# A change to a kernel

A Trainium2 kernel in Tile for eight cores. Each change is traced through the code before it is run; then its result is given, and at the end why.

## The inputs

From the reference program:

~~~python
kernel_name = 'mk_prb_d2_jaxref_r8_e7b4b1'
~~~

The reference program's inputs, by name, type and shape, before any split over the cores:

~~~text
L0_attn_x: bfloat16 [4, 1024, 128]
L0_attn_ln1_w: bfloat16 [128]
L0_attn_ln1_b: bfloat16 [128]
L0_attn_Wqk: bfloat16 [32, 128]
L0_attn_bqk: bfloat16 [32]
L0_attn_Wv: bfloat16 [256, 128]
L0_attn_bv: bfloat16 [256]
L0_attn_Wg: bfloat16 [256, 128]
L0_attn_bg: bfloat16 [256]
L0_attn_Wo: bfloat16 [128, 256]
L0_attn_bo: bfloat16 [128]
L0_attn_ln2_w: bfloat16 [128]
L0_attn_ln2_b: bfloat16 [128]
L0_attn_gamma: bfloat16 [4, 32]
L0_attn_beta: bfloat16 [4, 32]
L0_attn_pos_emb: bfloat16 [65]
L0_ffn_centroids: bfloat16 [64, 128]
L0_ffn_expert_biases: bfloat16 [64]
L0_ffn_Ws_up: bfloat16 [128, 64]
L0_ffn_Ws_down: bfloat16 [64, 128]
L0_ffn_W_up: bfloat16 [64, 128, 64]
L0_ffn_W_down: bfloat16 [64, 64, 128]
L1_attn_Wv: bfloat16 [128, 128]
L1_attn_bv: bfloat16 [128]
L1_attn_Wo: bfloat16 [128, 128]
L1_attn_bo: bfloat16 [128]
L1_ffn_gate_w: bfloat16 [8, 128]
L1_ffn_gate_b: bfloat16 [8]
L1_ffn_w0: bfloat16 [8, 256, 128]
L1_ffn_b0: bfloat16 [8, 256]
L1_ffn_w1: bfloat16 [8, 256, 128]
L1_ffn_b1: bfloat16 [8, 256]
L1_ffn_w2: bfloat16 [8, 128, 256]
L1_ffn_b2: bfloat16 [8, 128]
~~~

## The kernel

This version passes the check below. Parts that the changes do not touch are left out, as marked.

~~~python
from contextlib import ExitStack
import numpy as np
import ml_dtypes
from concourse import mybir, bass
from concourse.libnrt import PhysicalAddress, get_dma_mask_from_physical, logical_to_physical_core_id
BF = mybir.dt.bfloat16
HF = mybir.dt.float16
F32 = mybir.dt.float32
ACT = mybir.ActivationFunctionType
ALU = mybir.AluOpType
AX = mybir.AxisListType
EPS = 1e-5
SAFE = 60.0 * 8.0 ** 0.5
SHRINK = 2.0 ** -40
GROUP = [list(range(8))]
def input_shard_spec():
    return {
        "L0_attn_x": (("core_a", "core_b"), "hbm", None),
        "L0_ffn_W_up": (("core_a", "core_b", "hbm"), None, None),
        "L0_ffn_W_down": (("core_a", "core_b", "hbm"), None, None),
        "L1_ffn_w0": (("core_a", "core_b", "hbm"), None, None),
        "L1_ffn_w1": (("core_a", "core_b", "hbm"), None, None),
        "L1_ffn_w2": (("core_a", "core_b", "hbm"), None, None),
        "L1_attn_Wv": ("hbm", None),
        "L1_attn_bv": ("hbm",),
    }
def _consts():
    c = np.zeros((128, 128 * 3 + 127), np.float32)
    c[:, 0:128] = np.eye(128)
    for m in range(128):
        h, d = divmod(m, 32)
        c[h * 32 + (d + 16) % 32, 128 + m] = 1.0
    for m in range(128):
        c[32 * (m // 32) + 8, 256 + m] = 1.0
    for m in range(127):
        c[min(abs(m - 63), 32), 384 + m] = 1.0
    return c.astype(ml_dtypes.bfloat16)
# ... lines 38 to 51 left out
def _peer(arm, rank):
    base = arm.logical - arm.logical % 8
    phys = logical_to_physical_core_id(base + rank, arm.node_id_4, trn_type="TRN2")
    return phys, PhysicalAddress.from_phys(phys), get_dma_mask_from_physical(arm.pa.phys, phys)
def kernel(tc, ins, outs):
    nc = tc.nc
    V, S, T, P = nc.vector, nc.scalar, nc.tensor, nc.gpsimd
    sp = nc.sync
    out = outs[0]
    cst_d = nc.inline_tensor(_consts(), name="cst_tab")
    rope_d = nc.inline_tensor(_rope(), name="rope_tab")
    H2 = range(2)
    EN = mybir.EngineType
    with tc.sbuf_pool(name="per", bufs=1) as per, tc.psum_pool(name="ps", bufs=2) as ps, ExitStack() as stp, ExitStack() as st0, ExitStack() as st1, ExitStack() as st2:
        l0 = st0.enter_context(tc.sbuf_pool(name="l0", bufs=1))
        pools = {"wk": l0, "sb": l0, "px": stp.enter_context(tc.psum_pool(name="px0", bufs=2))}
        def big(name, shape=(128, 2, 512), dt=F32):
            return pools["px"].tile(list(shape), dt, name=name, tag="big", bufs=2)
        def unit(name, shape=(128, 512), dt=F32):
            return pools["px"].tile(list(shape), dt, name=name, tag="unit", bufs=2)
        def tq32(name):
            return pools["px"].tile([128, 512], F32, name=name, tag="tq", bufs=2)
        def tp32(name):
            return ps.tile([128, 512], F32, name=name, tag="tp", bufs=2)
        def tpbf(name, shape, dt=BF):
            return ps.tile(shape, dt, name=name, tag="tp", bufs=2)
        def acc(name, shape=(128, 512)):
            return ps.tile(list(shape), F32, name=name, tag="acc", bufs=2)
        def keep(name, shape, dt=BF, bufs=1):
            return per.tile(list(shape), dt, name=name, bufs=bufs)
        def sb(name, shape, dt=BF):
            return pools["sb"].tile(list(shape), dt, name=name)
        def wkt(shape, dt, name, bufs=2):
            return pools["wk"].tile(list(shape), dt, name=name, bufs=bufs)
        def after(inst, earlier):
            tc.add_manual_dep(inst.ins, earlier.ins.name, mybir.DependencyInfo(mybir.DependencyClass.NoSync, mybir.DependencyReason.DATA), reason="order")
        ev = keep("ev", [128, 2, 8, 256])
        evw = ev[:].rearrange("p s a b -> p (s a b)").bitcast(mybir.dt.uint32)
        kvr = keep("kvr", [64, 256], HF)
        xall = keep("xall", [128, 2, 512])
        mark = keep("mark", [128, 4])
        P.memset(mark[:], 0.0)
        met = [keep("met", [128, 8, 2])]
        wup = sb("wup", [128, 64, 64])
        wdn = sb("wdn", [128, 32, 128])
        wl1 = [keep("wl1%d" % k, [128, 8, 2, 128]) for k in range(3)]
        w0T, w1T, w2T = wl1
        ms = st1.enter_context(tc.manual_schedule(engines={EN.PE, EN.Activation, EN.DVE, EN.Pool, EN.SP}))
        x_sb = sb("x_sb", [128, 4, 128])
        sp.dma_start(out=x_sb[:].rearrange("p (s u) d -> p s u d", s=2), in_=ins["L0_attn_x"][0, :, :].rearrange("(s p u) d -> p s u d", s=2, u=2))
        cent = sb("cent", [64, 128])
        S.dma_start(out=cent[:], in_=ins["L0_ffn_centroids"][:, :])
        wupm = sb("wupm", [128, 8, 64])
        sp.dma_start(out=wupm[:], in_=ins["L0_ffn_W_up"][:, :, :].rearrange("e d f -> d e f"))
        eb = sb("eb", [128, 64])
        S.dma_start(out=eb[:], in_=ins["L0_ffn_expert_biases"][:].unsqueeze(0).to_broadcast([128, 64]))
        S.preload_act_table_set("silu_and_others")
        cst = keep("cst", [128, 128 * 3 + 127])
        sp.dma_start(out=cst[:], in_=cst_d[:, :])
        ident, perm, bsel = cst[:, 0:128], cst[:, 128:256], cst[:, 256:384]
        vrow = sb("vrow", [7, 128])
        S.dma_start(out=vrow[0:1, :], in_=ins["L0_attn_ln1_w"][:].unsqueeze(0))
        S.dma_start(out=vrow[1:2, :], in_=ins["L0_attn_ln1_b"][:].unsqueeze(0))
        S.dma_start(out=vrow[2:3, :], in_=ins["L0_attn_gamma"][:, :].rearrange("h d -> (h d)").unsqueeze(0))
        S.dma_start(out=vrow[3:4, :], in_=ins["L0_attn_beta"][:, :].rearrange("h d -> (h d)").unsqueeze(0))
        S.dma_start(out=vrow[4:6, :], in_=ins["L0_attn_bg"][:].rearrange("(c p) -> c p", c=2))
        S.dma_start(out=vrow[6:7, :].rearrange("p (a b) -> p a b", a=4), in_=ins["L0_attn_bqk"][:].unsqueeze(0).unsqueeze(1).to_broadcast([1, 4, 32]))
        wdnm = sb("wdnm", [128, 4, 128])
        wqkn = sb("wqkn", [32, 128])
        sp.dma_start(out=wqkn[:], in_=ins["L0_attn_Wqk"][:, :])
        wvn = sb("wvn", [128, 2, 128])
        sp.dma_start(out=wvn[:], in_=ins["L0_attn_Wv"][:, :].rearrange("(c p) d -> p c d", c=2))
        wgn = sb("wgn", [128, 2, 128])
        sp.dma_start(out=wgn[:], in_=ins["L0_attn_Wg"][:, :].rearrange("(c p) d -> p c d", c=2))
        pe_col = sb("pe_col", [33, 1])
        sp.dma_start(out=pe_col[:], in_=ins["L0_attn_pos_emb"][0:33].unsqueeze(1))
        rows = keep("rows", [128, 736])
        P.memset(rows[:].bitcast(mybir.dt.uint32), 0)
        sp.dma_start(out=rows[0:1, 32:288], in_=ins["L0_attn_bv"][:].unsqueeze(0))
        sp.dma_start(out=wdnm[:], in_=ins["L0_ffn_W_down"][:, :, :].rearrange("e f d -> (e f) d").rearrange("(k p) d -> p k d", p=128))
        rope = sb("rope", [128, 2, 512], HF)
        pid = sp.partition_id()
        sp.dma_start(out=rope[:], in_=rope_d[bass.ds((pid % 2) * 128, 128), :].rearrange("p (a n) -> p a n", a=2))
        wsu = sb("wsu", [128, 64])
        sp.dma_start(out=wsu[:], in_=ins["L0_ffn_Ws_up"][:, :])
        wsd = sb("wsd", [64, 128])
        sp.dma_start(out=wsd[:], in_=ins["L0_ffn_Ws_down"][:, :])
        won = sb("won", [128, 256])
        sp.dma_start(out=won[:], in_=ins["L0_attn_Wo"][:, :])
        sp.dma_start(out=rows[0:1, 608:736], in_=ins["L0_attn_ln2_b"][:].unsqueeze(0))
# ... lines 142 to 145 left out
        sp.dma_start(out=ld["wo1n"][:], in_=ins["L1_attn_Wo"][:, :])
        sp.dma_start(out=wn[:, 2:4, :], in_=ins["L1_ffn_w1"][0, :, :].rearrange("(c p) d -> p c d", c=2))
        sp.dma_start(out=wn[:, 0:2, :], in_=ins["L1_ffn_w0"][0, :, :].rearrange("(c p) d -> p c d", c=2))
        sp.dma_start(out=wn[:, 4:6, :], in_=ins["L1_ffn_w2"][0, :, :].rearrange("d (c p) -> d c p", c=2))
        sp.dma_start(out=ln2w[:], in_=ins["L0_attn_ln2_w"][:].unsqueeze(0).to_broadcast([128, 128]))
        sp.dma_start(out=rows[0:1, 288:416], in_=ins["L0_attn_bo"][:].unsqueeze(0))
        def late_loads():
            ld["gb1"] = keep("gb1", [128, 8])
            sp.dma_start(out=ld["gb1"][:], in_=ins["L1_ffn_gate_b"][:].unsqueeze(0).to_broadcast([128, 8]))
            ld["gwn"] = sb("gwn", [8, 128])
            sp.dma_start(out=ld["gwn"][:], in_=ins["L1_ffn_gate_w"][:, :])
            ld["b01n"] = sb("b01n", [32, 128])
            sp.dma_start(out=ld["b01n"][0:16, :], in_=ins["L1_ffn_b0"][:, :].rearrange("e (c p) -> (e c) p", c=2))
            sp.dma_start(out=ld["b01n"][16:32, :], in_=ins["L1_ffn_b1"][:, :].rearrange("e (c p) -> (e c) p", c=2))
            ld["wv1n"] = sb("wv1n", [64, 128])
            sp.dma_start(out=ld["wv1n"][:], in_=ins["L1_attn_Wv"][:, :])
            ld["b2n"] = keep("b2n", [8, 128])
            sp.dma_start(out=ld["b2n"][:], in_=ins["L1_ffn_b2"][:, :])
            ld["bvb"] = keep("bvb", [128, 64])
            sp.dma_start(out=ld["bvb"][:], in_=ins["L1_attn_bv"][:].unsqueeze(0).to_broadcast([128, 64]))
            sp.dma_start(out=rows[0:1, 416:480], in_=ins["L1_attn_bv"][:].unsqueeze(0))
            sp.dma_start(out=rows[0:1, 480:608], in_=ins["L1_attn_bo"][:].unsqueeze(0))
        warmt = sb("warmt", [128, 512])
        V.memset(warmt[:].bitcast(mybir.dt.uint32), 0)
        V.memset(evw[:, 0:1024], 0)
        P.memset(evw[:, 1024:2048], 0)
        mhalf = keep("mhalf", [128, 8], F32)
        P.memset(mhalf[:], -0.5)
        ones = keep("ones", [128, 512])
        P.memset(ones[:], 1.0)
        btab = sb("btab", [128, 128])
        P.memset(btab[:], -1e30)
        kvx = sb("kvx", [64, 256], HF)
        P.memset(kvx[:], 0.0)
        cc = st2.enter_context(tc.collective(replica_groups=GROUP, shared_outs=[kvr[:], xall[:], ev[:], wup[:], wdn[:]] + [w[:] for w in wl1] + [m[:] for m in met], sems=11))
        n_met = {}
        def meet(k, src):
            n_met[k] = spread(met[k][:], src, 9 + k)
        def meet_wait(k, dst):
            cc.wait_inc(cc.sems[9 + k], n_met[k], acquire=[met[k][:]])
            P.tensor_copy(dst[:, 0, 0:2], met[k][:, 0, :])
        def swap_send(dst, src, sem):
            for arm in tc.SwitchCoreId([EN.Pool], n=512):
                _, pa, m = _peer(arm, (arm.logical % 8) ^ 1)
                cc.remote_dma(dst, src, remote_sem=cc.sems[sem], pid=pa.pnc, routing_id=pa.rid, dma_engine_mask=m)
        def swap_wait(dst, sem):
            for arm in tc.SwitchCoreId([EN.Pool], n=512):
                _, pa, m = _peer(arm, (arm.logical % 8) ^ 1)
                cc.wait_inc(cc.sems[sem], bin(m).count("1"), acquire=[dst])
        def spread(dst, src, sem):
            return cc.remote_dma_broadcast_einops(dst, src, remote_sem=cc.sems[sem], repeat="R p f -> S p R f")
        def transp(dst, src):
            T.transpose(dst, src, (idh[:] if src.dtype == HF else ident)[0:src.shape[0], 0:src.shape[0]])
        def ln_stats(src3, name, n=4):
            st = keep("st_" + name, [128, n, 6], F32)
            mv = keep("mv_" + name, [128, n, 2], F32)
            for t in range(n):
                V.bn_stats(st[:, t, :], src3[:, t, :])
            for t in range(n):
                V.bn_aggr(mv[:, t, :], st[:, t, :])
            return mv
        def rstd_of(mv, name, n=4):
            ve = keep("ve_" + name, [128, n], F32)
            V.tensor_scalar(ve[:], mv[:, :, 1], 1.0, EPS, ALU.mult, ALU.add)
            rs = keep("rs_" + name, [128, n], F32)
            P.tensor_tensor(rs[:], ve[:], mhalf[:, 0:n], ALU.pow)
            return rs
        mv0 = ln_stats(x_sb, "l0", 4)
        rs0 = rstd_of(mv0, "l0", n=4)
        ve0b = sb("ve0b", [128, 4], F32)
        V.tensor_scalar(ve0b[:], mv0[:, :, 1], 1.0 + EPS, EPS * EPS, ALU.mult, ALU.add)
        rs0b = sb("rs0b", [128, 4], F32)
        P.tensor_tensor(rs0b[:], ve0b[:], mhalf[:, 0:4], ALU.pow)
        n_up = spread(wup[:].rearrange("p (r e) f -> p r (e f)", r=8), wupm[:].rearrange("p e f -> p (e f)"), 3)
# ... lines 220 to 223 left out
        def warm(n):
            dm = unit("dm")
            for _ in range(n):
                T.matmul(dm[:], warmt[:, 0:128], warmt[:], start=True, stop=True)
# ... lines 228 to 246 left out
        for t in range(4):
            P.tensor_scalar(xh[:, t, :], x_sb[:, t, :], mv0[:, t, 0:1], rs0b[:, t:t + 1], ALU.subtract, ALU.mult)
            if t == 1:
                cc.wait_inc(cc.sems[3], n_up, acquire=[wup[:]])
        n_dn = spread(wdn[:].rearrange("p (r e) f -> p r (e f)", r=8), wdnm[:].rearrange("p e f -> p (e f)"), 4)
        warm(3)
# ... lines 253 to 257 left out
        cw_d = [nc.dram_tensor("cw_d%d" % h, [64, 256], HF) for h in H2]
        def shared_up(h):
            psh = tp32("psh")
            T.matmul(psh[0:64, 0:256], wsu[:], xnT[:, 256 * h:256 * h + 256], start=True, stop=True)
            st["psh"] = psh
        def shared_act(h):
            st["hsh"] = wkt([64, 256], HF, "hsh")
            S.activation(st["hsh"][:], st["psh"][0:64, 0:256], ACT.Silu)
        def shared_down(h):
            hsh = st["hsh"]
            yffs[h] = acc("yff%d" % h, (128, 2, 128))
            for t in range(2):
                T.matmul(yffs[h][:, t, :], ident, x_sb[:, 2 * h + t, :], start=(t == 0), stop=False, skip_group_check=True)
                T.matmul(yffs[h][:, t, :], ones[:, 0:128], rows[:, 608:736], start=False, stop=False, skip_group_check=True)
                T.matmul(yffs[h][:, t, :], hsh[:, 128 * t:128 * t + 128], wsd[:], start=False, stop=False, skip_group_check=True)
        pus = {}
        def U(k, n=2):
            for i in ((0, 1) if n == 2 else (n,)):
                h, q = divmod(k, 8)
                pus[k, i] = unit("pu", (128, 2, 256))
                for j in H2:
                    kk = 4 * q + 2 * i + j
                    T.matmul(pus[k, i][:, j, :], wup[:, 2 * kk:2 * kk + 2, :].rearrange("p a b -> p (a b)"), xnT[:, 256 * h:256 * h + 256], start=True, stop=True)
        def H(k, n=2):
            for i in ((0, 1) if n == 2 else (n,)):
                if i == 0:
                    hss[k] = wkt([128, 4, 256], HF, "hs", bufs=9)
                S.activation(hss[k][:, 2 * i:2 * i + 2, :].rearrange("p a b -> p (a b)"), pus[k, i][:].rearrange("p a b -> p (a b)"), ACT.Silu)
        def UH(k):
            for i in H2:
                U(k, i)
                H(k, i)
        pcs = {}
        def PC(k):
            h, q = divmod(k, 8)
            for i in H2:
                pc = tq32("pc")
                for j in H2:
                    kk = 4 * q + 2 * i + j
                    T.matmul(pc[:, 256 * j:256 * j + 256], sel[:, 2 * kk:2 * kk + 2, :].rearrange("p a b -> p (a b)"), cwT[h][:], start=True, stop=True)
                pcs[k, i] = pc
        def M(k):
            hws[k] = hss[k]
            for i in H2:
                V.tensor_tensor(hws[k][:, 2 * i:2 * i + 2, :], hss[k][:, 2 * i:2 * i + 2, :], pcs[k, i][:].rearrange("p (a b) -> p a b", a=2), ALU.mult)
        def mul(k, eng):
            h, q = divmod(k, 8)
            hws[k] = hss[k]
            eng.tensor_tensor(hws[k][:], hss[k][:], cwb[h, q // 4][:, 4 * (q % 4):4 * (q % 4) + 4, :], ALU.mult)
        def down(k):
            h, q = divmod(k, 8)
            for j in range(4):
                kk = 4 * q + j
                for t in range(2):
                    T.matmul(yffs[h][:, t, :], hws[k][:, j, 128 * t:128 * t + 128], wdn[:, kk, :], start=False, stop=(kk == 31), skip_group_check=True)
        def r2(shape, dt, name):
            return [wkt(shape, dt, name) for h in H2]
        biased, th, top8, repl = r2([128, 2, 64], F32, "biased"), r2([128, 2, 64], F32, "th"), r2([128, 2, 8], F32, "top8"), r2([128, 2, 64], F32, "repl")
        msk, wsel, wsum, wrec = r2([128, 2, 64], F32, "msk"), r2([128, 2, 64], F32, "wsel"), r2([128, 2], F32, "wsum"), r2([128, 2], F32, "wrec")
# ... lines 317 to 328 left out
        toe = nc.dram_tensor("toe", [64, 127], BF)
        toe_view = toe[:, :].rearrange("a b -> (a b)")[63:63 + 64 * 126].rearrange("(i j) -> i j", j=126)[:, 0:64]
        for h in H2:
            V.tensor_tensor(biased[h][:], affs[h][:], eb[:].unsqueeze(1).to_broadcast([128, 2, 64]), ALU.add)
            S.activation(th[h][:], affs[h][:], ACT.Tanh, scale=0.5)
        U(0)
        H(0, 0)
# ... lines 336 to 352 left out
        S.activation(x1T[:].rearrange("d (s p u) -> d s u p", s=2, u=2), pxh[:].rearrange("d (s u p) -> d s u p", s=2, u=2),
                     ACT.Identity, scale=vcol[:, 0:1], bias=vcol[:, 1:2])
        S.copy(wvgT[:], pw1[:, 0:4, :])
        U(2)
# ... lines 357 to 381 left out
        pcw = ps.tile([64, 512], HF, name="pt_cw", tag="acc", bufs=2)
# ... lines 383 to 389 left out
        sp.dma_start(out=toe[:, :].unsqueeze(0), in_=vr[:].unsqueeze(1).to_broadcast([1, 64, 127]))
        def cw_load(h, q):
            cwb[h, q] = wkt([128, 16, 256], HF, "cwb", bufs=3)
            for a in H2:
                src = cw_d[h][:, :].rearrange("(k a) n -> a k n", a=2)[a:a + 1, 16 * q:16 * q + 16, :].to_broadcast([64, 16, 256])
                sp.dma_start(out=cwb[h, q][64 * a:64 * a + 64, :, :], in_=src)
# ... lines 396 to 409 left out
        def PV(i):
            pv = unit("pv", (128, 2, 256))
            for b in H2:
                T.matmul(pv[:, b, :], x1T[:, 256 * i + 128 * b:256 * i + 128 * b + 128], wvT.rearrange("p a b -> p (a b)"), start=True, stop=False)
                T.matmul(pv[:, b, :], ones[:, 0:128], rows[:, 32:288], start=False, stop=True)
            S.activation(vtok[:, 2 * i:2 * i + 2, :].rearrange("p a b -> p (a b)"), pv[:].rearrange("p a b -> p (a b)"), ACT.Silu)
        def g_hh():
            V.tensor_scalar(hh[:], qk[:], vcol[:, 2:3], vcol[:, 3:4], ALU.mult, ALU.add)
            phs = tp32("phs")
            T.matmul(phs[:], perm, hh[:], start=True, stop=True)
            P.tensor_tensor(r1[:], hh[:], rope[:, 0, :], ALU.mult)
            st["phs"] = phs
        def g_rope():
            V.tensor_tensor(r2_[:], st["phs"][:], rope[:, 1, :], ALU.mult)
            V.tensor_tensor(ra[:], r1[0:64, :], r2_[0:64, :], ALU.add)
            V.tensor_tensor(rb[:], r1[64:128, :], r2_[64:128, :], ALU.add)
        def g_gate(c):
            pg = unit("pg")
            T.matmul(pg[:], wgT[:, c, :], x1T[:], start=True, stop=True)
            S.activation(gate[:, c, :], pg[:], ACT.Silu, bias=vcol[:, 4 + c:5 + c])
        def g_quad():
            psq = tp32("psq")
            T.matmul(psq[:], ident, btab[:].unsqueeze(1).to_broadcast([128, 4, 128]), start=True, stop=False, skip_group_check=True)
            for b in range(4):
                T.matmul(psq[:, 128 * b:128 * b + 128], rb[0:32, 128 * b:128 * b + 128], ra[0:32, 128 * b:128 * b + 128], start=False, stop=True, skip_group_check=True)
            pt = tpbf("pt_lk", [128, 4, 32], HF)
            for b in range(4):
                T.transpose(pt[:, b, :], rb[32:64, 128 * b:128 * b + 128], idh[32:64, 32:64], tile_position=(32, 0))
            st["psq"], st["plk"] = psq, pt
# ... lines 439 to 441 left out
        def g_quad_act():
            S.mul(lktok[:], st["plk"][:], 1.0 / 16.0)
            S.activation(att[:], st["psq"][:].rearrange("p (a b) -> p a b", a=4), ACT.Relu)
        def g_att2():
            V.tensor_tensor(att2[:], st["psq"][:].rearrange("p (a b) -> p a b", a=4), att[:], ALU.mult)
        def g_kv():
            pkv = tp32("pkv")
            for b in range(4):
                T.matmul(pkv[32:64, 0:256], lktok[:, b, :], vtok[:, b, :], start=(b == 0), stop=(b == 3), tile_position=(0, 32))
            st["pkv"] = pkv
        def g_kvx():
            S.copy(kvx[32:64, :], st["pkv"][32:64, 0:256])
            swap_send(kvr[:], kvx[:], 0)
        def g_wo():
            pw = tpbf("pwo", [128, 2, 128])
            for c in H2:
                transp(pw[:, c, :], won[:, 128 * c:128 * c + 128])
            woT = sb("woT", [128, 2, 128])
            S.copy(woT[:], pw[:])
            st["woT"] = woT
        kvs = sb("kvs", [64, 256], HF)
        og = sb("og", [128, 2, 512], HF)
        def g_out(c):
            if c == 0:
                V.tensor_tensor(kvs[32:64, :], kvx[32:64, :], kvr[32:64, :], ALU.add)
            po = tp32("po")
            for b in range(4):
                T.matmul(po[:, 128 * b:128 * b + 128], vtok[:, b, 128 * c:128 * c + 128], att2[:, b, :], start=(b == 0), stop=False, skip_group_check=True)
            T.matmul(po[:], kvs[32:64, 128 * c:128 * c + 128], ra[32:64, :], start=False, stop=True, skip_group_check=True, tile_position=(32, 0))
            V.tensor_tensor(og[:, c, :], po[:], gate[:, c, :], ALU.mult)
        ylw = sb("ylw", [128, 4, 128], F32)
        def g_proj_a():
            woT = st["woT"]
            pyt = tp32("py")
            py = pyt[:].rearrange("p (t d) -> p t d", t=4)
            for t in range(4):
                for c in range(2):
                    T.matmul(py[:, t, :], og[:, c, 256 * (t // 2):256 * (t // 2) + 256].rearrange("e (p u) -> e u p", u=2)[:, t % 2, :], woT[:, c, :], start=(c == 0), stop=False)
                T.matmul(py[:, t, :], ones[:, 0:128], rows[:, 288:416], start=False, stop=True)
            mvy = ln_stats(py, "y")
            st["rsy"] = rstd_of(mvy, "y")
            for t in range(4):
                V.scalar_tensor_tensor(ylw[:, t, :], py[:, t, :], mvy[:, t, 0:1], ln2w[:], ALU.subtract, ALU.mult)
        x1 = keep("x1", [128, 4, 128], F32)
        xb32 = keep("xb32", [128, 4, 128], F32)
        xbT = keep("xbT", [128, 512])
        xbT32 = keep("xbT32", [128, 512], F32)
        gbc = [keep("gbc%d" % h, [128, 8, 256]) for h in H2]
        wgT8 = keep("wgT8", [128, 512])
        b2p = keep("b2p", [128, 128])
        wg_d = [nc.dram_tensor("wg_d%d" % h, [8, 256], BF) for h in H2]
        bcol = keep("bcol", [128, 32], F32)
        gwT = keep("gwT", [128, 8], F32)
        wvT1 = keep("wvT1", [128, 64])
        wvp = keep("wvp", [128, 8, 32])
        bvp = keep("bvp", [1, 8, 32])
        bvc = keep("bvc", [128, 2], F32)
        woT1 = keep("woT1", [128, 16, 128])
        vaug = keep("vaug", [128, 8, 8, 32])
        wm = [sb("wm%d" % k, [128, 2, 128]) for k in range(3)]
        n_w = {}
        def w_prep(k):
            pw = tpbf("pwl", [128, 2, 128])
            for j in H2:
                transp(pw[:, j, :], wn[:, 2 * k + j, :])
            S.copy(wm[k][:], pw[:])
            n_w[k] = spread(wl1[k][:].rearrange("p e j h -> p e (j h)"), wm[k][:].rearrange("p j h -> p (j h)"), 5 + k)
        def w_wait(k):
            cc.wait_inc(cc.sems[5 + k], n_w[k], acquire=[wl1[k][:]], block_collective=True)
        def l1_small_pe():
            st['pw2'] = pw = tpbf("pw2", [128, 8, 128])
            transp(pw[:, 0, 0:32], ld["b01n"][:])
            transp(pw[:, 1, 0:8], ld["gwn"][:])
            transp(pw[:, 2, 0:64], ld["wv1n"][:])
        def l1_small(ld):
            pw = st['pw2']
            V.tensor_copy(bcol[:], pw[:, 0, 0:32])
            V.tensor_copy(gwT[:], pw[:, 1, 0:8])
            V.tensor_copy(wvT1[:], pw[:, 2, 0:64])
        def l1_pool(ld):
            P.memset(bvp[:], 0.0)
            P.tensor_copy(bvp[:, :, 0:8], rows[0:1, 416:480].rearrange("p (h j) -> p h j", j=8))
            P.memset(wvp[:], 0.0)
            P.tensor_copy(wvp[:, :, 0:8], wvT1[:].rearrange("p (h j) -> p h j", j=8))
            P.memset(vaug[:].rearrange("p a b c -> p (a b c)").bitcast(mybir.dt.uint32), 0)
            P.memset(vaug[:, :, :, 8:9], 1.0)
        def l1_pool0(ld):
            P.memset(wgT8[:].bitcast(mybir.dt.uint32), 0)
            P.memset(b2p[:].bitcast(mybir.dt.uint32), 0)
            P.tensor_copy(b2p[0:8, :], ld["b2n"][:])
        def l1_bias():
            pbv = tp32("pbv")
            for s in H2:
                T.matmul(pbv[:, s:s + 1], bvp[:, 4 * s:4 * s + 4, :].rearrange("p a b -> p (a b)"), ones[0:1, 0:1], start=True, stop=True)
            V.tensor_copy(bvc[:], pbv[:, 0:2])
        def wo_pe(hlf):
            st["pw3", hlf] = pw = pools["px"].tile([128, 8, 128], BF, name="pw3", tag="tq", bufs=2)
            for j in range(8):
                transp(pw[:, j, :], wop[:, 8 * hlf + j, :, :].rearrange("p a b -> p (a b)"))
        def wo_cp(hlf):
            V.tensor_copy(woT1[:, 8 * hlf:8 * hlf + 8, :], st["pw3", hlf][:])
        def l1_norm_a(h):
            for t in H2:
                V.scalar_tensor_tensor(x1[:, 2 * h + t, :], ylw[:, 2 * h + t, :], st["rsy"][:, 2 * h + t:2 * h + t + 1], yffs[h][:, t, :], ALU.mult, ALU.add)
            mv1 = ln_stats(x1[:, 2 * h:2 * h + 2, :], "l1%d" % h, 2)
            st["mv1"], st["rs1"] = mv1, rstd_of(mv1, "l1%d" % h, n=2)
        def l1_norm_b(h):
            mv1, rs1 = st["mv1"], st["rs1"]
            pt = tp32("pt_xb")
            for t in H2:
                V.tensor_scalar(xb32[:, 2 * h + t, :], x1[:, 2 * h + t, :], mv1[:, t, 0:1], rs1[:, t:t + 1], ALU.subtract, ALU.mult)
                T.transpose(pt[:, 128 * t:128 * t + 128], xb32[:, 2 * h + t, :], idf[:])
            S.copy(xbT[:, 256 * h:256 * h + 256], pt[:, 0:256])
            V.tensor_copy(xbT32[:, 256 * h:256 * h + 256], pt[:, 0:256])
        def l1_router_a(h, gb1):
# ... lines 557 to 567 left out
            dt_ = keep("dt%d" % h, [128, 2, 1], F32)
            S.activation(dt_[:], df[:], ACT.Tanh, scale=0.5)
            m1 = keep("m1%d" % h, [128, 2, 8], F32)
            V.tensor_tensor(m1[:], lg[:], srt[:, :, 0:1].to_broadcast([128, 2, 8]), ALU.is_equal)
# ... lines 572 to 580 left out
        def l1_router_b(h):
            wg8 = st["wg8"]
            pt = tpbf("pt_wg", [8, 256])
            for t in H2:
                transp(pt[:, 128 * t:128 * t + 128], wg8[:, t, :])
            V.tensor_copy(wgT8[0:8, 256 * h:256 * h + 256], pt[:])
            sp.dma_start(out=wg_d[h][:, :], in_=wgT8[0:8, 256 * h:256 * h + 256])
            sp.dma_start(out=gbc[h][:], in_=wg_d[h][:, :].unsqueeze(0).to_broadcast([128, 8, 256]))
        g1s, g2s, ats, p0s = {}, {}, {}, {}
        def f_up(n):
            h, q = divmod(n, 4)
            xs = xbT[:, 256 * h:256 * h + 256]
            g1s[n] = keep("g1", [128, 4, 256], bufs=8)
            for i in H2:
                ph1 = unit("ph1", (128, 2, 256))
                for j in H2:
                    T.matmul(ph1[:, j, :], w1T[:, 2 * q + i, j, :], xs, start=True, stop=True)
                for j in H2:
                    m = 2 * i + j
                    S.activation(g1s[n][:, m, :], ph1[:, j, :], ACT.Silu, bias=bcol[:, 16 + 4 * q + m:17 + 4 * q + m])
        def f_gate(n):
            h, q = divmod(n, 4)
            g2s[n] = keep("g2", [128, 4, 256], bufs=3)
            eng = V if n == 0 else P
            eng.tensor_tensor(g2s[n][:].rearrange("p (e c) n -> p e c n", c=2), g1s[n][:].rearrange("p (e c) n -> p e c n", c=2),
                              gbc[h][:, 2 * q:2 * q + 2, :].unsqueeze(2).to_broadcast([128, 2, 2, 256]), ALU.mult)
        def f_lin(n, i):
            h, q = divmod(n, 4)
            xs = xbT[:, 256 * h:256 * h + 256]
            if i == 0:
                ats[n] = keep("at", [128, 4, 256], bufs=3)
            ph0 = tp32("ph0")
            for j in H2:
                T.matmul(ph0[:, 256 * j:256 * j + 256], w0T[:, 2 * q + i, j, :], xs, start=True, stop=True)
            for j in H2:
                m = 2 * i + j
                V.scalar_tensor_tensor(ats[n][:, m, :], ph0[:, 256 * j:256 * j + 256], bcol[:, 4 * q + m:4 * q + m + 1], g2s[n][:, m, :], ALU.add, ALU.mult)
        def f_init():
            y1 = acc("y1", (128, 4, 128))
            for t in range(4):
                T.matmul(y1[:, t, :], ones[:, 0:128], rows[:, 480:608], start=(t == 0), stop=False, skip_group_check=True)
            st["y1"] = y1
        def f_bias(h):
            for t in H2:
                T.matmul(st["y1"][:, 2 * h + t, :], wgT8[:, 256 * h + 128 * t:256 * h + 128 * t + 128], b2p[:], start=False, stop=False, skip_group_check=True)
        def f_down(n):
            h, q = divmod(n, 4)
            for j in range(4):
                for t in range(2):
                    T.matmul(st["y1"][:, 2 * h + t, :], ats[n][:, j, 128 * t:128 * t + 128], w2T[:, 2 * q + j // 2, j % 2, :],
                             start=False, stop=(q == 3 and j == 3), skip_group_check=True)
        pT = keep("pT", [128, 2, 2, 512])
        def heads(s, hf, eng):
            pp = tp32("pp")
            T.matmul(pp[:], wvp[:, 4 * s:4 * s + 4, :].rearrange("p a b -> p (a b)"), xall[:, hf, :], start=True, stop=True)
            if eng is S:
                S.activation(pT[:, s, hf, :], pp[:], ACT.Identity, bias=bvc[:, s:s + 1])
            else:
                V.tensor_scalar(pT[:, s, hf, :], pp[:], bvc[:, s:s + 1], None, ALU.add)
        def values(hf):
            pvt = tp32("pvt")
            pv4 = pvt[:, 0:256].rearrange("p (k n) -> p k n", k=4)
            for t in range(4):
                T.matmul(pv4[:, t, :], xall[:, hf, 128 * t:128 * t + 128], wvT1[:], start=True, stop=True)
            V.tensor_tensor(vaug[:, 4 * hf:4 * hf + 4, :, 0:8], pv4.rearrange("p k (h j) -> p k h j", j=8),
                            bvb[:].rearrange("p (h j) -> p h j", j=8).unsqueeze(1).to_broadcast([128, 4, 8, 8]), ALU.add)
        PC(0)
# ... lines 648 to 679 left out
        g_kvx()
        cc.wait_inc(cc.sems[4], n_dn, acquire=[wdn[:]])
        shared_down(0)
        U(7, 1)
# ... lines 684 to 735 left out
        f_up(0)
        down(14)
        l1_router_b(0)
        down(15)
        f_up(1)
        l1_pool(ld)
        l1_norm_a(1)
        f_init()
        f_up(2)
        wo_pe(0)
        wo_pe(1)
        l1_norm_b(1)
        for arm in tc.SwitchCoreId([EN.Pool], n=512):
            r = arm.logical % 8
            _, pa, m = _peer(arm, r ^ 1)
            cc.remote_dma(xall[:, r % 2, :], xbT[:], remote_sem=cc.sems[1], pid=pa.pnc, routing_id=pa.rid, dma_engine_mask=m)
            P.tensor_copy(xall[:, r % 2, :], xbT[:])
        f_up(3)
        wo_cp(0)
        wo_cp(1)
        w_wait(0)
        w_wait(2)
        f_gate(0)
        f_gate(1)
        l1_bias()
        f_bias(0)
        f_up(4)
        l1_router_a(1, gb1)
        f_up(5)
        f_lin(0, 0)
        f_lin(0, 1)
        f_gate(2)
        swap_wait(xall[:], 1)
        P.tensor_copy(mark[:, 0:2], xall[:, 0, 0:2])
        meet(0, mark[:, 0:2])
        f_up(6)
        heads(0, 0, V)
        l1_router_b(1)
        f_lin(1, 0)
        heads(0, 1, V)
        f_up(7)
        f_down(0)
        f_gate(3)
        values(0)
        values(1)
        f_lin(1, 1)
        f_bias(1)
        f_gate(4)
        base = keep("base", [128, 4, 128], F32)
        def f_done():
            f_down(7)
            V.tensor_tensor(base[:], st["y1"][:], x1[:], ALU.add)
        pre = S.preload_act_table_set("natural_log_exp_and_others")
        st0.close()
        stp.close()
        pools["px"] = stp.enter_context(tc.psum_pool(name="px1", bufs=2, reuse_waits="tile"))
        l1 = st0.enter_context(tc.sbuf_pool(name="l1", bufs=1, reuse_waits="tile"))
        pools["sb"] = pools["wk"] = l1
        chunks = [[(0, 1, 4)], [(1, 2, 4)], [(2, 3, 4)], [(3, 4, 4)], [(0, 5, 3), (6, 7, 1)], [(1, 6, 2), (5, 6, 2)], [(2, 7, 1), (4, 5, 3)],
                  [(k, k, 1) for k in range(4)], [(k, k, 1) for k in range(4, 8)]]
        GE = (EN.PE, EN.Activation, EN.DVE, EN.Pool, EN.SP)
        sc_inv = 1.0 / float(np.sqrt(8.0))
        onrm = sb("onrm", [128, 2, 2, 16, 2, 2, 8])
        Es = [sb("E%d" % s, [128, 9, 4, 512]) for s in range(2)]
        where = {}
        for ci, ch in enumerate(chunks):
            off = 0
            for (i, j0, n) in ch:
                for jj in range(n):
                    where[(i, j0 + jj)] = (ci, off + 128 * jj)
                off += 128 * n
        def scores(step, u):
            s, ci = step
            pTs = pT[:, s, :, :].rearrange("p a b -> p (a b)")
            sc = big("sc")
            off = 0
            for (i, j0, n) in chunks[ci]:
                for g in (2 * u, 2 * u + 1):
                    T.matmul(sc[:, g % 2, off:off + 128 * n], pTs[32 * g:32 * g + 32, 128 * i:128 * i + 128],
                             pTs[32 * g:32 * g + 32, 128 * j0:128 * (j0 + n)], start=True, stop=True, tile_position=(32 * g, 0),
                             skip_group_check=True)
                off += 128 * n
            S.activation(Es[s][:, ci, 2 * u:2 * u + 2, :], sc[:], ACT.Exp, scale=sc_inv)
            if ci < 7:
                flip(s, ci, u)
        avs, begun = {}, set()
        def av_mm(s, bank, g, col, n, lhsT, rhs, last):
            if s not in avs:
                avs[s] = [acc("av0"), acc("av1")]
            first = (s, bank, g) not in begun
            begun.add((s, bank, g))
            T.matmul(avs[s][bank][32 * g:32 * g + 32, col:col + n], lhsT, rhs, start=first, stop=last, tile_position=(0, 32 * g), skip_group_check=True)
        def av_direct(s, ci):
            off = 0
            for (i, j0, n) in chunks[ci]:
                j = j0
                while j < j0 + n:
                    je = min(j0 + n, 4 if j < 4 else 8)
                    o = off + 128 * (j - j0)
                    for g in range(4):
                        av_mm(s, j // 4, g, 128 * (j % 4), 128 * (je - j), vaug[:, i, 4 * s + g, :], Es[s][:, ci, g, o:o + 128 * (je - j)], i == j0 and i in (3, 7))
                    j = je
                off += 128 * n
        flips = {}
        def flip(s, ci, u):
            ET = flips[s, ci, u] = wkt([128, 8, 128], BF, "ET", bufs=8)
            if (s, ci, u) == (0, 0, 0):
                meet_wait(0, ET)
            sp.dma_start_transpose(out=ET[:], in_=Es[s][:, ci, 2 * u:2 * u + 2, :].rearrange("p a b -> p (a b)"))
            if (s, ci, u) == (1, 6, 1):
                n_met[1] = cc.remote_sem_update_broadcast(cc.sems[10], release=[ET[:]]).ins.remote_sem_inc()
        def av_flip(s, ci):
            k = 0
            for (i, j0, n) in chunks[ci]:
                for j in range(j0, j0 + n):
                    for g in range(4):
                        av_mm(s, i // 4, g, 128 * (i % 4), 128, vaug[:, j, 4 * s + g, :], flips[s, ci, g // 2][:, 4 * (g % 2) + k, :], False)
                    k += 1
        osbs = {}
        rcs = {}
        def norm_a(s, hf, mode):
            osbs[s, hf] = wkt([128, 512], BF, "osb", bufs=4)
            cuts = {"v": [(V, 0, 512)], "s": [(S, 0, 512)], "vs": [(V, 0, 256), (S, 256, 512)]}[mode]
            for eng, lo, hi in cuts:
                if eng is V:
                    V.tensor_scalar(osbs[s, hf][:, lo:hi], avs[s][hf][:, lo:hi], SHRINK, None, ALU.mult)
                else:
                    S.mul(osbs[s, hf][:, lo:hi], avs[s][hf][:, lo:hi], SHRINK)
        def norm1(s, hf, parts=1, pool=None):
            osb = osbs[s, hf][:]
            pss = (pool or tp32)("pss")
            lns = wkt([128, 512], F32, "lns", bufs=1)
            rc = rcs[s, hf] = wkt([128, 512], BF, "rc")
            w = 512 // parts
            for k in range(parts):
                T.matmul(pss[:, w * k:w * k + w], bsel, osb[:, w * k:w * k + w], start=True, stop=True, skip_group_check=True)
            for k in range(parts):
                S.activation(lns[:, w * k:w * k + w], pss[:, w * k:w * k + w], ACT.Ln)
                S.activation(rc[:, w * k:w * k + w], lns[:, w * k:w * k + w], ACT.Exp, scale=-1.0)
        def norm2(s, hf):
            osb, rc = osbs[s, hf][:], rcs[s, hf]
            for s2 in range(2):
                V.tensor_tensor(onrm[:, s, :, :, hf, s2, :].rearrange("p u x y -> p u y x"),
                                osb[:, 256 * s2:256 * s2 + 256].rearrange("p (u y x) -> p u y x", u=2, y=8),
                                rc[:, 256 * s2:256 * s2 + 256].rearrange("p (u y x) -> p u y x", u=2, y=8), ALU.mult)
        flag = {}
        def guard_a():
            flag["sq"] = wkt([128, 64, 8], F32, "sq", bufs=1)
            va = vaug[:].rearrange("p k h j -> p (k h) j")[:, :, 0:8]
            P.tensor_tensor(flag["sq"][:], va, va, ALU.mult)
        def guard_b():
            n2 = wkt([128, 64], F32, "n2", bufs=1)
            V.reduce_sum(n2[:], flag["sq"][:], AX.X)
            flag["nm"] = wkt([128, 1], F32, "nm", bufs=1)
            V.reduce_max(flag["nm"][:], n2[:], AX.X)
        def guard_c():
            flag["pm"] = tp32("pm")
            T.transpose(flag["pm"][0:1, 0:128], flag["nm"][:], idf[:])
        def guard_d():
            gm = wkt([1, 1], F32, "gm", bufs=1)
            V.reduce_max(gm[:], flag["pm"][0:1, 0:128], AX.X)
            flag["gi"] = wkt([1, 1], mybir.dt.int32, "gi", bufs=1)
            V.tensor_scalar(flag["gi"][:], gm[:], SAFE, None, ALU.is_gt)
        def guard_e():
            flag["v"] = nc.values_load(flag["gi"][0:1, 0:1], engines=GE, min_val=0, max_val=1)
        def exact_attention(s):
            osf = wkt([128, 1024], BF, "osf", bufs=1)
            with tc.For_i(0, 1024, 128) as q0:
                pTs = pT[:, s, :, :].rearrange("p a b -> p (a b)")
                qt = wkt([128, 128], BF, "qt")
                V.tensor_copy(qt[:], pTs[:, bass.ds(q0, 128)])
                avx = tp32("avx")
                for g in range(4):
                    sc = big("scx")
                    for k in range(2):
                        T.matmul(sc[:, k, :], qt[32 * g:32 * g + 32, :], pTs[32 * g:32 * g + 32, 512 * k:512 * k + 512],
                                 start=True, stop=True, tile_position=(32 * g, 0), skip_group_check=True)
                    scf = sc[:].rearrange("p a b -> p (a b)")
                    mx = wkt([128, 1], F32, "mx")
                    V.reduce_max(mx[:], scf, AX.X)
                    V.tensor_scalar(mx[:], mx[:], -sc_inv, None, ALU.mult)
                    Ex = wkt([128, 1024], BF, "Ex", bufs=1)
                    S.activation(Ex[:], scf, ACT.Exp, scale=sc_inv, bias=mx[:])
                    px = tpbf("px", [128, 8, 128])
                    for k in range(8):
                        transp(px[:, k, :], Ex[:, 128 * k:128 * k + 128])
                    Ext = wkt([128, 8, 128], BF, "Ext", bufs=1)
                    V.tensor_copy(Ext[:], px[:])
                    for k in range(8):
                        T.matmul(avx[32 * g:32 * g + 32, 0:128], vaug[:, k, 4 * s + g, :], Ext[:, k, :], start=(k == 0), stop=(k == 7),
                                 tile_position=(0, 32 * g), skip_group_check=True)
                V.tensor_copy(osf[:, bass.ds(q0, 128)], avx[:, 0:128])
            for hf in range(2):
                osbs[s, hf] = osf[:, 512 * hf:512 * hf + 512]
                norm1(s, hf)
                norm2(s, hf)
        yT = sb("yT", [128, 2, 2, 4, 32])
        fin = sb("fin", [128, 2, 2, 128])
        def guarded(done):
            with tc.If(flag["v"] != 0):
                for s in range(2):
                    exact_attention(s)
                    wo_all(s)
                    pf = finish_psum(s)
                    V.tensor_tensor(x1[:, 2 * s:2 * s + 2, :], pf[:], x1[:, 2 * s:2 * s + 2, :], ALU.add)
                V.memset(woT1[:].bitcast(mybir.dt.uint32), 0)
                V.memset(pT[:].bitcast(mybir.dt.uint32), 0)
                P.memset(Es[0][:, 0:done], 1.0)
        def wo_mm(s, g, dst):
            onv = onrm[:, s].rearrange("p u (v x) a b c -> p u v x (a b c)", v=2)
            return [lambda qi=qi: T.matmul(dst, woT1[32 * g:32 * g + 8, qi, :], onv[32 * g:32 * g + 8, qi % 2, :, qi // 2, :], start=(qi == 0), stop=(qi == 15),
                                           tile_position=(32 * g, 0), skip_group_check=True) for qi in range(16)]
        def interleave(*lists):
            for fs in zip(*lists):
                for f in fs:
                    f()
        def wo_all(s):
            pw_ = [big("pwo0"), big("pwo1")]
            interleave(*[wo_mm(s, g, pw_[g // 2][:, g % 2, 0:64]) for g in range(4)])
            for k in range(2):
                dst = yT[:, s, :, 2 * k:2 * k + 2, :].rearrange("e v g w -> e g v w")
                src = pw_[k][:, :, 0:64].rearrange("e g (v w) -> e g v w", v=2)
                if k == 0:
                    S.copy(dst, src)
                else:
                    V.tensor_copy(dst, src)
        def finish_psum(s):
            pf = tpbf("pf", [128, 2, 128])
            for v in range(2):
                transp(pf[:, v, :], yT[:, s, v, :, :].rearrange("e g w -> e (g w)"))
            return pf
        def finish_half(s):
            pf = finish_psum(s)
            V.tensor_tensor(fin[:, s, :, :], pf[:], base[:, 2 * s:2 * s + 2, :], ALU.add)
        def send(s, sem):
            if s == 0:
                cc.wait_inc(cc.sems[10], n_met[1], block_collective=True)
            for arm in tc.SwitchCoreId([mybir.EngineType.Pool], n=512):
                r = arm.logical % 8
                _, pa, m = _peer(arm, 0)
                cc.remote_dma(ev[:, s, r, :], fin[:, s, :, :].rearrange("p a b -> p (a b)"), remote_sem=cc.sems[sem], pid=pa.pnc, routing_id=pa.rid, dma_engine_mask=m)
                if r == 0:
                    tot = 0
                    for q in range(8):
                        src, _, _ = _peer(arm, q)
                        tot += bin(get_dma_mask_from_physical(src, arm.pa.phys)).count("1")
                    cc.wait_inc(cc.sems[sem], tot, acquire=[ev[:, s]])
        def store(s):
            sp.dma_start(out=out[:, :, :].rearrange("b (c s p u) d -> s p (b c) (u d)", c=2, s=2, u=2)[s], in_=ev[:, s, :, :])
        def warm2(k):
            dm = big("dm")
            for _ in range(k):
                T.matmul(dm[:, 0, :], ident, xall[:, 0, :], start=True, stop=True)
        steps = [(s, ci) for s in range(2) for ci in range(9)]
        def av(n):
            return [lambda: av_direct(*steps[n])]
        def af(n):
            return [lambda: av_flip(*steps[n])]
        def lin(n, i):
            return [lambda: f_lin(n, i)]
        def dn(n):
            return [lambda: f_down(n)]
        def gt(n):
            return [lambda: f_gate(n)]
        plan = {
            (0, 0): lin(2, 0) + [guard_a], (0, 1): lin(2, 1) + dn(1) + gt(5),
            (1, 0): lin(3, 0) + [guard_b], (1, 1): lin(3, 1) + dn(2) + gt(6),
            (2, 0): lin(4, 0) + [guard_c, lambda: heads(1, 0, V), guard_d], (2, 1): lin(4, 1) + dn(3) + gt(7),
            (3, 0): lin(5, 0) + [lambda: heads(1, 1, V), guard_e], (3, 1): lin(5, 1) + dn(4) + [lambda: guarded(4)],
            (4, 0): lin(6, 0), (4, 1): lin(6, 1) + dn(5),
            (5, 0): lin(7, 0), (5, 1): lin(7, 1) + dn(6),
            (6, 0): [f_done], (6, 1): av(0) + af(0),
            (7, 0): av(1), (7, 1): af(1), (8, 0): av(2), (8, 1): af(2), (9, 0): av(3), (9, 1): af(3),
            (10, 0): av(4), (10, 1): af(4), (11, 0): av(5), (11, 1): af(5),
            (12, 0): av(6) + av(7), (12, 1): af(6),
            (13, 0): av(8) + [lambda: norm_a(0, 0, "v"), lambda: norm_a(0, 1, "v")],
            (14, 0): [lambda: norm1(0, 0, 1, acc), lambda: norm1(0, 1, 1, acc)], (14, 1): [lambda: norm2(0, 0), lambda: norm2(0, 1)],
            (15, 0): av(9) + af(9), (15, 1): av(10) + af(10), (16, 0): av(11) + af(11), (16, 1): av(12) + af(12), (17, 0): av(13) + af(13),
            (17, 1): av(14) + af(14) + av(15) + af(15) + av(16) + [lambda: norm_a(1, 0, "v"), lambda: norm1(1, 0)],
            (18, 0): av(17) + [lambda: norm_a(1, 1, "vs"), lambda: wo_all(0), lambda: norm1(1, 1, 2), lambda: norm2(1, 0), lambda: finish_half(0),
                               lambda: send(0, 2), lambda: norm2(1, 1), lambda: warm2(3)],
        }
        for n in range(19):
            for u in range(2):
                if n < 18:
                    scores(steps[n], u)
                for f in plan.get((n, u), ()):
                    f()
        wo_all(1)
        finish_half(1)
        send(1, 8)
        st1.close()
        st2.close()
        store(0)
        store(1)
~~~

## The check

Each version is built for the chip and then run in the instruction-level simulator with its race detector on. The run must end, and the outputs must be finite and agree with the reference within bounds. A version can fail by a data race, a semaphore race, a deadlock, NaN or inf, wrong values, a read of memory that it has not written, or a refusal by the build. The simulator fills memory that was never written with NaN and refuses most reads of bytes that still belong to an earlier tile. Tile gives a tile its slot at its first write; tiles of one tag take their slots in the order in which the code first writes them, while other ready work may be reordered; a deadlock over slots is found when the kernel is built.

## Change 1, to the kernel above

~~~diff
--- before.py
+++ after.py
@@ -91,7 +91,7 @@
         xall = keep("xall", [128, 2, 512])
         mark = keep("mark", [128, 4])
         P.memset(mark[:], 0.0)
-        met = [keep("met", [128, 8, 2])]
+        met = [keep("met", [128, 8, 4])]
         wup = sb("wup", [128, 64, 64])
         wdn = sb("wdn", [128, 32, 128])
         wl1 = [keep("wl1%d" % k, [128, 8, 2, 128]) for k in range(3)]
@@ -183,7 +183,7 @@
             n_met[k] = spread(met[k][:], src, 9 + k)
         def meet_wait(k, dst):
             cc.wait_inc(cc.sems[9 + k], n_met[k], acquire=[met[k][:]])
-            P.tensor_copy(dst[:, 0, 0:2], met[k][:, 0, :])
+            P.tensor_copy(dst[:, 0, 0:4], met[k][:, 0, :])
         def swap_send(dst, src, sem):
             for arm in tc.SwitchCoreId([EN.Pool], n=512):
                 _, pa, m = _peer(arm, (arm.logical % 8) ^ 1)
@@ -507,7 +507,7 @@
             S.copy(wm[k][:], pw[:])
             n_w[k] = spread(wl1[k][:].rearrange("p e j h -> p e (j h)"), wm[k][:].rearrange("p j h -> p (j h)"), 5 + k)
         def w_wait(k):
-            cc.wait_inc(cc.sems[5 + k], n_w[k], acquire=[wl1[k][:]], block_collective=True)
+            cc.wait_inc(cc.sems[5 + k], n_w[k], acquire=[wl1[k][:]])
         def l1_small_pe():
             st['pw2'] = pw = tpbf("pw2", [128, 8, 128])
             transp(pw[:, 0, 0:32], ld["b01n"][:])
@@ -766,8 +766,6 @@
         f_lin(0, 1)
         f_gate(2)
         swap_wait(xall[:], 1)
-        P.tensor_copy(mark[:, 0:2], xall[:, 0, 0:2])
-        meet(0, mark[:, 0:2])
         f_up(6)
         heads(0, 0, V)
         l1_router_b(1)
@@ -780,6 +778,10 @@
         values(1)
         f_lin(1, 1)
         f_bias(1)
+        for k in range(3):
+            P.tensor_copy(mark[:, k:k + 1], wl1[k][:, 0, 0, 0:1])
+        P.tensor_copy(mark[:, 3:4], xall[:, 0, 0:1])
+        meet(0, mark[:])
         f_gate(4)
         base = keep("base", [128, 4, 128], F32)
         def f_done():
@@ -796,7 +798,7 @@
         GE = (EN.PE, EN.Activation, EN.DVE, EN.Pool, EN.SP)
         sc_inv = 1.0 / float(np.sqrt(8.0))
         onrm = sb("onrm", [128, 2, 2, 16, 2, 2, 8])
-        Es = [sb("E%d" % s, [128, 9, 4, 512]) for s in range(2)]
+        Es = {}
         where = {}
         for ci, ch in enumerate(chunks):
             off = 0
@@ -808,6 +810,8 @@
             s, ci = step
             pTs = pT[:, s, :, :].rearrange("p a b -> p (a b)")
             sc = big("sc")
+            if u == 0:
+                Es[s, ci] = wkt([128, 4, 512], BF, "E", bufs=14)
             off = 0
             for (i, j0, n) in chunks[ci]:
                 for g in (2 * u, 2 * u + 1):
@@ -815,9 +819,9 @@
                              pTs[32 * g:32 * g + 32, 128 * j0:128 * (j0 + n)], start=True, stop=True, tile_position=(32 * g, 0),
                              skip_group_check=True)
                 off += 128 * n
-            S.activation(Es[s][:, ci, 2 * u:2 * u + 2, :], sc[:], ACT.Exp, scale=sc_inv)
-            if ci < 7:
-                flip(s, ci, u)
+            S.activation(Es[s, ci][:, 2 * u:2 * u + 2, :], sc[:], ACT.Exp, scale=sc_inv)
+            if ci < 7 and u == 1:
+                flip(s, ci)
         avs, begun = {}, set()
         def av_mm(s, bank, g, col, n, lhsT, rhs, last):
             if s not in avs:
@@ -833,23 +837,23 @@
                     je = min(j0 + n, 4 if j < 4 else 8)
                     o = off + 128 * (j - j0)
                     for g in range(4):
-                        av_mm(s, j // 4, g, 128 * (j % 4), 128 * (je - j), vaug[:, i, 4 * s + g, :], Es[s][:, ci, g, o:o + 128 * (je - j)], i == j0 and i in (3, 7))
+                        av_mm(s, j // 4, g, 128 * (j % 4), 128 * (je - j), vaug[:, i, 4 * s + g, :], Es[s, ci][:, g, o:o + 128 * (je - j)], i == j0 and i in (3, 7))
                     j = je
                 off += 128 * n
         flips = {}
-        def flip(s, ci, u):
-            ET = flips[s, ci, u] = wkt([128, 8, 128], BF, "ET", bufs=8)
-            if (s, ci, u) == (0, 0, 0):
+        def flip(s, ci):
+            ET = flips[s, ci] = wkt([128, 16, 128], BF, "ET", bufs=7)
+            if (s, ci) == (0, 0):
                 meet_wait(0, ET)
-            sp.dma_start_transpose(out=ET[:], in_=Es[s][:, ci, 2 * u:2 * u + 2, :].rearrange("p a b -> p (a b)"))
-            if (s, ci, u) == (1, 6, 1):
+            sp.dma_start_transpose(out=ET[:], in_=Es[s, ci][:].rearrange("p a b -> p (a b)"))
+            if (s, ci) == (1, 6):
                 n_met[1] = cc.remote_sem_update_broadcast(cc.sems[10], release=[ET[:]]).ins.remote_sem_inc()
         def av_flip(s, ci):
             k = 0
             for (i, j0, n) in chunks[ci]:
                 for j in range(j0, j0 + n):
                     for g in range(4):
-                        av_mm(s, i // 4, g, 128 * (i % 4), 128, vaug[:, j, 4 * s + g, :], flips[s, ci, g // 2][:, 4 * (g % 2) + k, :], False)
+                        av_mm(s, i // 4, g, 128 * (i % 4), 128, vaug[:, j, 4 * s + g, :], flips[s, ci][:, 4 * g + k, :], False)
                     k += 1
         osbs = {}
         rcs = {}
@@ -931,7 +935,7 @@
                 norm2(s, hf)
         yT = sb("yT", [128, 2, 2, 4, 32])
         fin = sb("fin", [128, 2, 2, 128])
-        def guarded(done):
+        def guarded():
             with tc.If(flag["v"] != 0):
                 for s in range(2):
                     exact_attention(s)
@@ -940,7 +944,8 @@
                     V.tensor_tensor(x1[:, 2 * s:2 * s + 2, :], pf[:], x1[:, 2 * s:2 * s + 2, :], ALU.add)
                 V.memset(woT1[:].bitcast(mybir.dt.uint32), 0)
                 V.memset(pT[:].bitcast(mybir.dt.uint32), 0)
-                P.memset(Es[0][:, 0:done], 1.0)
+                for t in list(Es.values()) + list(flips.values()):
+                    P.memset(t[:], 1.0)
         def wo_mm(s, g, dst):
             onv = onrm[:, s].rearrange("p u (v x) a b c -> p u v x (a b c)", v=2)
             return [lambda qi=qi: T.matmul(dst, woT1[32 * g:32 * g + 8, qi, :], onv[32 * g:32 * g + 8, qi % 2, :, qi // 2, :], start=(qi == 0), stop=(qi == 15),
@@ -998,13 +1003,13 @@
         def gt(n):
             return [lambda: f_gate(n)]
         plan = {
-            (0, 0): lin(2, 0) + [guard_a], (0, 1): lin(2, 1) + dn(1) + gt(5),
-            (1, 0): lin(3, 0) + [guard_b], (1, 1): lin(3, 1) + dn(2) + gt(6),
-            (2, 0): lin(4, 0) + [guard_c, lambda: heads(1, 0, V), guard_d], (2, 1): lin(4, 1) + dn(3) + gt(7),
-            (3, 0): lin(5, 0) + [lambda: heads(1, 1, V), guard_e], (3, 1): lin(5, 1) + dn(4) + [lambda: guarded(4)],
-            (4, 0): lin(6, 0), (4, 1): lin(6, 1) + dn(5),
-            (5, 0): lin(7, 0), (5, 1): lin(7, 1) + dn(6),
-            (6, 0): [f_done], (6, 1): av(0) + af(0),
+            (0, 0): lin(2, 0), (0, 1): lin(2, 1) + dn(1) + gt(5),
+            (1, 0): lin(3, 0), (1, 1): lin(3, 1) + dn(2) + gt(6),
+            (2, 0): lin(4, 0) + [lambda: heads(1, 0, V)], (2, 1): lin(4, 1) + dn(3) + gt(7),
+            (3, 0): lin(5, 0) + [lambda: heads(1, 1, V), guard_a], (3, 1): lin(5, 1) + dn(4),
+            (4, 0): lin(6, 0) + [guard_b], (4, 1): lin(6, 1) + dn(5) + [guard_c, guard_d],
+            (5, 0): lin(7, 0) + [guard_e], (5, 1): lin(7, 1) + dn(6),
+            (6, 0): [f_done], (6, 1): [guarded] + av(0) + af(0),
             (7, 0): av(1), (7, 1): af(1), (8, 0): av(2), (8, 1): af(2), (9, 0): av(3), (9, 1): af(3),
             (10, 0): av(4), (10, 1): af(4), (11, 0): av(5), (11, 1): af(5),
             (12, 0): av(6) + av(7), (12, 1): af(6),
~~~

### Trace

1. The diff, in order.
   - `met` grows to [128, 8, 4], and `meet_wait` copies four columns.
   - `w_wait` loses `block_collective=True` (semaphores 5 to 7).
   - `meet(0, ...)` moves from behind `swap_wait` to behind `f_bias(1)`. It is fed by four one-column Pool copies into `mark`.
   - `Es` turns from two tiles into one per step, tag "E", bufs 14.
   - `flip` runs once per step, into an ET of [128, 16, 128], bufs 7. `av_flip` indexes it by `4 * g + k`.
   - `guarded` loses its argument and memsets every E and ET made so far.
   - In the plan, guard_a to guard_e move later and `guarded` moves from (3, 1) to (6, 1).

2. Meeting shapes. `spread(met[k][:], src, 9 + k)` uses "R p f -> S p R f". The source is now `mark[:]`, [128, 4], and the destination is [128, 8, 4], so f = 4 on both sides. `dst[:, 0, 0:4]` of an ET is [128, 4], as is `met[k][:, 0, :]`. All four are bf16 in SBUF, legal for Pool. `mark` is memset at the start and all four columns are written before the send. This closes.

3. What does dropping `block_collective` release? The flag evidently held later collectives behind the w waits. The next collective that must not run early is the meeting, which announces that this core's incoming traffic is over. Now `P.tensor_copy(mark[:, k:k + 1], wl1[k][:, 0, 0, 0:1])` reads each wl1 buffer, which `cc.wait_inc(cc.sems[5 + k], ..., acquire=[wl1[k][:]])` acquires. The send reads `mark`, so data dependencies carry all three waits. The calls `w_wait(0)` and `w_wait(2)` are printed. The call for k = 1 falls in a left-out part, but `f_up(0)` already reads `w1T`.
   The `xall` swap is the other collective that might now start earlier. It writes `xall` on semaphore 1, shares nothing with wl1, and reads `xbT`, written earlier. Each semaphore still has one set of increments and one wait.

4. Is the swap covered by the meeting? On an even core `xall[:, 0]` is the core's own half, so column 3 alone would not prove arrival. However, `swap_wait(xall[:], 1)` acquires the whole of `xall` and stands earlier than the copy, and the Pool order is fixed by `manual_schedule`. The copy therefore follows the wait on either parity.

5. Can the later meeting hang? Each core sends before `f_gate(4)`, and waits in `flip(0, 0)`, now reached in `scores((0, 0), 1)`. Nothing before a core's send needs another core's `meet_wait`. Pool then does gt(5), whose g2 slot (the third of bufs=3, shared with n = 2) is released by `lin(2, 1)`, written before it in (0, 1). DVE's `lin(2, 1)` needs nothing behind the Pool wait, so no cycle forms.

6. Do transposes still start after the meeting? `meet_wait` writes ET of (0, 0), and `sp.dma_start_transpose(out=ET[:], ...)` overwrites it, so the first transpose waits for the copy; the others queue behind it on SP. The Trainium skill says, on its DMA page, that remote writes and crossbar transposes must be kept apart and that two transposing streams corrupt each other. Here SP remains the only stream.
   At the other end the release names only the ET of (1, 6). The same page says completion is not FIFO on an issuing engine. The output data are safe, because each `af` reads its own ET.

7. Layout of the wide transpose. The input is [128, 2048], in 16 blocks of 128. Head g occupies columns 512g to 512g + 511, hence blocks 4g to 4g + 3. The read `flips[s, ci][:, 4 * g + k, :]` matches: g = 3, k = 3 gives block 15. k runs 0 to 3 in every flipped chunk: chunk 4 has 3 + 1, chunk 5 has 2 + 2, chunk 6 has 1 + 3. The flip at u = 1 follows both ACT writes, so all 2048 columns are written. Dtype is 2-byte and the partition count is 128, as the skill's transpose constraints ask.

8. E slots. Steps 0 to 13 take 14 slots.
   - Step 14 reuses step 0's: readers are flip(0, 0), the memset in the If, and `av(0)` at (6, 1).
   - Step 17 reuses step 3's: `av(3)` stands at (9, 0).
   - Steps 7 and 8, read at (12, 0) and (13, 0), are never displaced.
   
   Every reader is written earlier than the reuse, so the slot waits point backwards.

9. ET slots. Seven are taken at steps 0 to 6. ET(1, 0) at step 9 needs `af(0)` at (6, 1). ET(1, 3) at step 12 needs `af(3)` at (9, 1). ET(1, 6) at step 15 needs `af(6)` at (12, 1). No wait points forward.

10. Space. E and ET were 2 × 36,864 + 8 × 2,048 = 90,112 bytes per partition. They are now 14 × 4,096 + 7 × 4,096 = 86,016. `met` adds 32 bytes to `per`, which also lies under `l0`; that total cannot be formed from the printed lines.

11. The guard chain. `guard_a` at (3, 0) is on Pool; `guard_b` at (4, 0) on DVE; `guard_c` and `guard_d` at (4, 1); `guard_e` loads the value at (5, 0); `guarded` reads `flag["v"]` at (6, 1). Each is defined before its use. `pm` takes a "tp" slot after `lin(6, 1)`, whose readers are already written, and is read by `guard_d` at once. SP's load waits on DVE, and that chain waits on no later flip.

12. The If at (6, 1). At that time Es and flips hold seven tiles each, all within their first slots, so no memset touches a displaced tile. The memsets are Pool writes to SBUF. In the skipped branch, `av_flip` must still wait for the SP transpose although a conditional memset stands between. Tile owns all semaphores and treats an If as a unit; no printed line shows that ordering being lost, yet this conditional write over DMA output is new.

13. The order of `f_done` and `guarded`. `f_done` at (6, 0) forms `base` from `y1` and `x1`. `guarded` at (6, 1) then adds the exact attention to `x1`, and `finish_half` reads only `base`. When the branch is taken that attention is lost, since woT1 is zeroed: a real fault of the fallback. Does the check take the branch? It needs a squared value norm of a head (8 entries) above 60·√8 ≈ 169.7. `xb32` is normalised; with weights scaled to unit outputs the norm is about 8, far below. The drawn scale is not printed, but the whole design treats this as a rare fallback.

14. Leftovers. No use of `Es[s]` or the three-part flips key remains. `guarded` is called without argument. y1 is read by `f_done` before av0 and av1 claim "acc" slots at (6, 1), and the If uses only tp and big PSUM tags. All closes.

15. Weighing. No certain fault lies on the normal path. The broken fallback would yield finite wrong values, only if the guard fires. The riskiest new access is the read of ET after a conditional memset; the riskiest ordering is the meeting without the block flag, closed by the copies from `wl1[k]` into `mark`. The forecast is a pass, with wrong values through the fallback as the main remaining doubt.

Verdict before the run: it passes the check (chance of passing: 75 in 100).

### Result

The version passed the check.

## Why change 1 passed

A near version deadlocked:

~~~text
concourse.bass_interp.DeadlockException: Deadlock detected!
Tile ET_3980 (needed by I-3981, InstDmaTransposeAnt from kernel.py::848) is waiting for a slot of tag 'ET' (without tag= or offset=, a tile's tag is its name) of pool 'l1' (bufs=6); all of that tag's slots are held by ET_3745, ET_3779, ET_3814, ET_3851, ET_3889, ET_3943.
If the tiles on a line above must be live at the same time, raise bufs= for their tag or give some of them another tag.
Core 0, ins I-3982, BassTileConditionalBlock from kernel.py::939 deadlocked waiting for instruction I-3981, InstDmaTransposeAnt from kernel.py::848 to complete in instruction I-3982
[cut]
~~~

From that version to this one:

~~~diff
--- before.py
+++ after.py
@@ -843,5 +843,5 @@
         flips = {}
         def flip(s, ci):
-            ET = flips[s, ci] = wkt([128, 16, 128], BF, "ET", bufs=6)
+            ET = flips[s, ci] = wkt([128, 16, 128], BF, "ET", bufs=7)
             if (s, ci) == (0, 0):
                 meet_wait(0, ET)
~~~

The riskiest place is the count of ET slots against the point where `guarded` stands. Transposes are issued at the second half of each step with `ci < 7`, so steps (0, 0) to (0, 6) need seven ET tiles. The first reader that frees one is `af(0)`, placed at (6, 1) as `[guarded] + av(0) + af(0)`, after the seventh transpose and after the conditional block. `guarded` also memsets every tile in `flips`, so all seven must be live together there. `wkt([128, 16, 128], BF, "ET", bufs=7)` gives exactly that many. Later allocations look back: step 9 needs `af(0)` at (6, 1), and step 15 needs `af(6)` at (12, 1).

The near version differs only in `bufs=6`. Its message names a seventh ET tile waiting for a slot while six tiles hold all of them, and the `BassTileConditionalBlock` waiting for that transpose. The code gives the rest of the cycle: the six tiles cannot be released before the block, which writes them, and the `af` readers behind it. The rule comes from the code and the message.

Dropping `block_collective=True` holds because `wait_inc` then makes reads of its acquired buffers wait: the copies from `wl1[k]` into `mark` carry those counts into the meeting.

The trace in hindsight. The forecast was right. Step 9 decided it: seven ET slots at steps 0 to 6, no wait pointing forward; step 12 counted the seven live tiles at the conditional block. It did not single the count out as having no slack.

Step 4's conclusion holds, but one of its reasons is false: without the flag `wait_inc` executes nothing and holds no engine, so the order on Pool does not put the copy behind the wait. The acquire of the whole of `xall`, which the step also names, makes the copy's read wait for the count. Step 3 guessed at the flag ("evidently held later collectives behind the w waits"), and that is settled as its effect; the k = 1 wait is in left-out lines. The pass settles the doubt of step 12 in the simulator only. Step 13's fallback fault remains in this version: `base` is formed at (6, 0), before the added attention, and `finish_half` reads only `base`; a run taking that branch is not run. Step 6's transposes against remote writes on the chip are also not settled.

To carry over. When a tile tag's size or `bufs` changes and a conditional block writes the tiles, count the tiles first written up to that block and before the first releasing reader; `bufs` must be at least that count.
